# A change to a kernel

A Trainium2 kernel in raw Bass. Each change is traced through the code before it is run; then its result is given, and at the end why.

## The inputs

From the reference program:

~~~python
kernel_name = 'mk_xattn_ffn_d4_seqx_r8_a59b2f'
~~~

The reference program's inputs, by name, type and shape:

~~~text
x: float32 [32, 128, 128]
ctx_1024: float32 [32, 128, 128]
L0_xattn_Wg: float32 [128, 8]
L0_xattn_bg: float32 [8]
L0_xattn_W1: float32 [8, 128, 512]
L0_xattn_b1: float32 [8, 512]
L0_xattn_W2: float32 [8, 512, 128]
L0_xattn_b2: float32 [8, 128]
L0_ffn_centroids: float32 [8, 128]
L0_ffn_routing_bias: float32 [8]
L0_ffn_Wfc_r: float32 [8, 512, 128]
L0_ffn_Wproj_r: float32 [8, 128, 512]
L0_ffn_Wfc_sh: float32 [2, 512, 128]
L0_ffn_Wproj_sh: float32 [2, 128, 512]
L1_xattn_Wq: float32 [128, 128]
L1_xattn_bq: float32 [128]
L1_xattn_Wk: float32 [128, 128]
L1_xattn_bk: float32 [128]
L1_xattn_Wv: float32 [128, 128]
L1_xattn_bv: float32 [128]
L1_xattn_Wo: float32 [128, 128]
L1_xattn_bo: float32 [128]
L1_ffn_gate_w: float32 [8, 128]
L1_ffn_fc1_w: float32 [8, 512, 128]
L1_ffn_fc1_b: float32 [8, 1, 512]
L1_ffn_fc2_w: float32 [8, 512, 128]
L1_ffn_fc2_b: float32 [8, 1, 128]
L2_xattn_w_concat: float32 [128, 128]
L2_ffn_weight: float32 [128, 128]
L2_ffn_bias: float32 [128]
L3_xattn_Wq: float32 [16, 128, 8]
L3_xattn_Wk: float32 [16, 128, 8]
L3_xattn_Wv: float32 [16, 128, 8]
L3_xattn_Wo: float32 [128, 128]
L3_ffn_router_w: float32 [32, 128]
L3_ffn_router_bias: float32 [32]
L3_ffn_gate_w: float32 [32, 128, 128]
L3_ffn_up_w: float32 [32, 128, 128]
L3_ffn_down_w: float32 [32, 128, 128]
L3_ffn_sgate_w: float32 [512, 128]
L3_ffn_sup_w: float32 [512, 128]
L3_ffn_sdown_w: float32 [128, 512]
~~~

## The kernel

This version passes the check below. Parts that the changes do not touch are left out, as marked.

~~~python
from contextlib import ExitStack
import numpy as np
import concourse.bass as bass
from concourse import mybir
F32 = mybir.dt.float32
F32R = mybir.dt.float32r
BF16 = mybir.dt.bfloat16
F16 = mybir.dt.float16
FP8 = mybir.dt.float8e4
U32 = mybir.dt.uint32
ALU = mybir.AluOpType
ACT = mybir.ActivationFunctionType
AX = mybir.AxisListType
D = 128
TILES = 32
N = TILES * D
CH = 512
CHUNKS = N // CH
TPC = CH // D
PAIRS = CHUNKS // 2
EPS = 1e-5
EP = 40
MAXE = 36
# ... lines 24 to 30 stand in the diff
        self.sem, self.base, self.per, self.slots = sem, base, per, slots
        self.credit = per * slots
    def done(self, i):
        return i * self.per + (self.base + self.per * (1 + self.slots))
    def free(self, i):
        return i * self.per + (self.base + self.per)
class Chain:
    def __init__(self, sem):
        self.sem, self.count = sem, 0
    def __call__(self, eng, instruction):
        self.count += 1
        instruction.then_inc(self.sem, 1)
        eng.wait_ge(self.sem, self.count)
class Core:
    def __init__(self, nc, ctx):
        self.nc, self.ctx, self.counters, self.chains = nc, ctx, {}, {}
        self.passed = ctx.enter_context(nc.semaphore("s_passed"))
    def sb(self, name, shape, dt=F32, ctx=None):
        return (ctx or self.ctx).enter_context(self.nc.sbuf_tensor(name, shape, dt))
    def ps(self, name, ctx, shape=(128, CH), dt=F32):
        return ctx.enter_context(self.nc.psum_tensor(name, list(shape), dt))
    def counter(self, name, items, per=1, slots=2):
        if name not in self.counters:
            self.counters[name] = [self.ctx.enter_context(self.nc.semaphore(f"s_{name}")), 0]
        sem, base = self.counters[name]
        self.counters[name][1] += (items + slots) * per
        return Counter(sem, base, per, slots)
    def chain(self, name):
        if name not in self.chains:
            self.chains[name] = Chain(self.ctx.enter_context(self.nc.semaphore(f"s_{name}")))
        return self.chains[name]
def cols(i, n=CH):
    return bass.ds(i * n, n)
def mm3(pe, out, ah, al, bh, bl, start=True, stop=True):
    pe.matmul(out, ah, bh, start=start, stop=False)
    pe.matmul(out, ah, bl, start=False, stop=False)
# ... lines 67 to 72 stand in the diff
        stage = k.sb("ctx_stage", [128, 2, CH], F32, here)
        wr = k.sb("router_w", [D, 8], F32, here)
        br = k.sb("router_b", [128, 8], F32, here)
        ps = [k.ps(f"ps_logit{u}", here) for u in range(2)]
        loaded = k.counter("loaded", 4, 16)
# ... lines 78 to 82 left out
        made = k.chain("constants")
        block = here.enter_context(nc.Block())
        @block.sync
        def _(sp):
            sp.nop().then_inc(loaded.sem, loaded.credit)
            for a in arrived:
                sp.nop().then_inc(a.sem, a.credit)
            sp.dma_start(wr[:], router_w).then_inc(loaded.sem, 16)
            sp.dma_start(br[:], router_b.partition_broadcast(128)).then_inc(loaded.sem, 16)
            with sp.Fori(0, PAIRS) as it:
                for u in range(2):
                    c = it * 2 + u
                    sp.wait_ge(low.sem, low.free(c))
                    sp.sem_inc(k.passed, 1)
                    sp.wait_ge(scored.sem, scored.free(c))
                    sp.sem_inc(k.passed, 1)
                    sp.dma_start(stage[:, u], ctxT[:, cols(c)]).then_inc(arrived[u].sem, 16)
            sp.dma_start(k.X[:, :N // 2], x[:, :N // 2]).then_inc(loaded.sem, 16)
            sp.dma_start(k.X[:, N // 2:], x[:, N // 2:]).then_inc(loaded.sem, 16)
            sp.wait_ge(loaded.sem, loaded.done(3))
        @block.gpsimd
        def _(pool):
            made(pool, pool.memset(k.ident[:], 0.0))
# ... lines 106 to 116 stand in the diff
                dve.nop().then_inc(s.sem, s.credit)
            dve.wait_ge(loaded.sem, loaded.done(1))
            with dve.Fori(0, PAIRS) as it:
                for u in range(2):
                    c = it * 2 + u
                    dve.wait_ge(arrived[u].sem, arrived[u].done(it))
                    hi, lo = (k.context[:, cols(c, TPC), part, :] for part in range(2))
# ... lines 124 to 128 left out
                    dve.tensor_tensor(
                        logits[:, cols(c, TPC * 8)].rearrange("p (t e) -> p t e", e=8),
                        ps[u][:, :TPC * 8].rearrange("p (t e) -> p t e", e=8),
                        br[:].unsqueeze(1).to_broadcast([128, TPC, 8]), ALU.add).then_inc(kept.sem, 1)
        @block.tensor
        def _(pe):
            pe.nop().then_inc(scored.sem, scored.credit)
            pe.wait_ge(loaded.sem, loaded.done(1))
            with pe.Fori(0, PAIRS) as it:
                for u in range(2):
                    c = it * 2 + u
                    pe.wait_ge(arrived[u].sem, arrived[u].done(it))
                    pe.wait_ge(kept.sem, kept.free(c))
                    for t in range(TPC):
# ... lines 143 to 149 stand in the diff
        bst = k.sb(f"{name}_bst", [128, 2, TPC, 6], F32, here)
        agg = k.sb(f"{name}_agg", [128, 2, TPC, 2], F32, here)
        mv = k.sb(f"{name}_mv", [128, TILES * 2], F32, here)
        var = k.sb(f"{name}_var", [128, TILES], F32, here)
        std = k.sb(f"{name}_std", [128, TILES], F32, here)
        rstd = k.sb(f"{name}_rstd", [128, TILES], F32, here)
# ... lines 156 to 181 left out
        if router:
            wr_dram, br_dram, E, logits = router
# ... lines 184 to 196 left out
        loaded = k.counter("loaded", n_loads, 16) if n_loads else None
        block = here.enter_context(nc.Block())
        if n_loads:
            @block.sync
            def _(sp):
                sp.nop().then_inc(loaded.sem, loaded.credit)
                if router:
                    sp.dma_start(wr[:], wr_dram).then_inc(loaded.sem, 16)
                    if br_dram is not None:
                        sp.dma_start(br[:], br_dram.partition_broadcast(128)).then_inc(loaded.sem, 16)
                if quant:
                    sp.dma_start(wf[:], w_dram).then_inc(loaded.sem, 16)
                    sp.dma_start(bq[:], b_dram).then_inc(loaded.sem, 16)
                sp.wait_ge(loaded.sem, loaded.done(n_loads - 1))
        @block.scalar
        def _(act):
# ... lines 213 to 238 left out
        def _(pe):
# ... lines 240 to 250 left out
            if n_loads:
                pe.wait_ge(loaded.sem, loaded.done(n_loads - 1))
            if quant:
                pe.wait_ge(wquant.sem, wquant.done(0))
            with pe.Fori(0, PAIRS) as it:
# ... lines 256 to 262 left out
                for u in range(2):
                    c = it * 2 + u
                    if router:
                        pe.wait_ge(taken.sem, taken.done(c))
                        pe.wait_ge(kept.sem, kept.free(c))
                        for t in range(TPC):
                            last = pe.matmul(psl[u][:, E * t:E * t + E], xs[:, u, D * t:D * t + D], wr[:],
                                             start=True, stop=True, skip_group_check=True)
                        last.then_inc(scored.sem, 1)
                    if quant:
# ... lines 273 to 278 stand in the diff
                pool.nop().then_inc(xn_added.sem, xn_added.credit)
                with pool.Fori(0, PAIRS) as it:
                    for u in range(2):
                        c = it * 2 + u
                        pool.wait_ge(normed.sem, normed.done(c))
                        pool.tensor_tensor(k.X[:, cols(c)], k.X[:, cols(c)],
                                                        xn[:, u].rearrange("p t d -> p (t d)"), ALU.add) \
                                                            .then_inc(xn_added.sem, 1)
        @block.vector
        def _(dve):
            for s in (added, stats, merged, kept_mv, var_eps, inverted, normed, high, low, kept, wquant):
                dve.nop().then_inc(s.sem, s.credit)
            if n_loads:
                dve.wait_ge(loaded.sem, loaded.done(n_loads - 1))
# ... lines 293 to 369 left out
def finish_phase(k, out):
    nc = k.nc
    with ExitStack() as here:
# ... lines 373 to 378 left out
        block = here.enter_context(nc.Block())
        @block.scalar
        def _(act):
            act.nop().then_inc(staged.sem, staged.credit)
            with act.Fori(0, PAIRS) as it:
                for u in range(2):
                    c = it * 2 + u
                    act.wait_ge(returned.sem, returned.free(c))
                    act.sem_inc(k.passed, 1)
                    act.activation(ystage[:, u], k.Y[:, cols(c)], ACT.Copy).then_inc(staged.sem, 1)
        @block.tensor
        def _(pe):
            pe.nop().then_inc(returned.sem, returned.credit)
            with pe.Fori(0, PAIRS) as it:
                for u in range(2):
                    c = it * 2 + u
                    pe.wait_ge(staged.sem, staged.done(c))
                    pe.wait_ge(added.sem, added.free(c))
                    for t in range(TPC):
                        last = pe.transpose(psa[u][:, D * t:D * t + D], ystage[:, u, D * t:D * t + D], k.ident[:])
                    last.then_inc(returned.sem, 1)
        @block.vector
        def _(dve):
            dve.nop().then_inc(added.sem, added.credit)
            with dve.Fori(0, PAIRS) as it:
                for u in range(2):
                    c = it * 2 + u
                    dve.wait_ge(returned.sem, returned.done(c))
                    dve.tensor_tensor(k.X[:, cols(c)], k.X[:, cols(c)], psa[u][:], ALU.add).then_inc(added.sem, 1)
        @block.sync
        def _(sp):
            sp.nop().then_inc(stored.sem, stored.credit)
            with sp.Fori(0, PAIRS) as it:
                for u in range(2):
                    c = it * 2 + u
                    sp.wait_ge(added.sem, added.done(c))
                    sp.sem_inc(k.passed, 1)
                    sp.dma_start(out[:, cols(c)], k.X[:, cols(c)]).then_inc(stored.sem, 16)
            sp.wait_ge(stored.sem, stored.done(CHUNKS - 1))
def route_phase(k, name, E, top, logits, rule, shared=0, bias=None, cap=None):
    nc = k.nc
    W = TILES * E
    with ExitStack() as here:
# ... lines 422 to 430 left out
        psc = [k.ps(f"{name}_psc{u}", here, (128, CH), BF16) for u in range(2)]
        br = k.sb(f"{name}_br", [128, E], F32, here) if bias is not None else None
        loaded = k.counter("loaded", 1, 16) if bias is not None else None
# ... lines 434 to 452 left out
        block = here.enter_context(nc.Block())
# ... lines 454 to 456 left out
        def _(sp):
            if bias is not None:
                sp.nop().then_inc(loaded.sem, loaded.credit)
                sp.dma_start(br[:], bias.partition_broadcast(128)).then_inc(loaded.sem, 16)
                sp.wait_ge(loaded.sem, loaded.done(0))
        @block.gpsimd
        def _(pool):
            pool.nop().then_inc(ready.sem, ready.credit)
            for e in range(E):
                last = pool.memset(rev[:, e:e + 1], float(E - e))
            const(pool, last)
            if cap is not None:
                const(pool, pool.memset(ones[:], 1.0))
                const(pool, pool.affine_select(out=before[:], in_=ones[:], compare_op=ALU.is_gt, fill=0.0,
                                               base=0, pattern=[[1, 128]], channel_multiplier=-1))
            const(pool, pool.memset(parts[:], 0.0))
            if shared:
                const(pool, pool.memset(parts[:, :, 0, E:E + shared], 1.0))
            pool.nop().then_inc(ready.sem, 1)
        @block.scalar
        def _(act):
# ... lines 478 to 498 left out
        def _(pe):
            for s in (pturned, counted):
                pe.nop().then_inc(s.sem, s.credit)
            if cap is not None:
                pe.wait_ge(ready.sem, ready.done(0))
                pe.wait_ge(masks_ready.sem, masks_ready.done(0))
                pe.matmul(ps_in[:, :top * W], before[:], bits[:], start=True, stop=True)
                pe.matmul(ps_all[:, :top * W], ones[:], bits[:], start=True, stop=True).then_inc(counted.sem, 1)
            with pe.Fori(0, PAIRS) as it:
                for u in range(2):
                    c = it * 2 + u
                    pe.wait_ge(pstaged.sem, pstaged.done(c))
                    pe.wait_ge(pkept.sem, pkept.free(c))
                    for t in range(TPC):
                        last = pe.transpose(psc[u][:3 * EP, D * t:D * t + D], pstage[:, u, t], k.identb[:])
                    last.then_inc(pturned.sem, 1)
        @block.vector
        def _(dve):
# ... lines 517 to 560 left out
            if cap is not None:
# ... lines 562 to 565 left out
                src, dst, s = total[0], total[1], E
                while s < top * W:
                    link(dve, dve.tensor_copy(dst[:, :s], src[:, :s]))
                    link(dve, dve.tensor_tensor(dst[:, s:], src[:, s:], src[:, :top * W - s], ALU.add))
                    src, dst, s = dst, src, 2 * s
# ... lines 571 to 589 left out
def moe_phase(k, name, E, kind, w_dram, b1_dram=None, b2_dram=None):
# ... lines 591 to 595 left out
    Q = WC // 4
    HB = CH if glu else 2 * CH
# ... lines 598 to 602 left out
    with ExitStack() as here:
# ... lines 604 to 614 left out
        psc = [k.ps(f"{name}_psc{u}", here) for u in range(2)]
# ... lines 616 to 618 left out
        loaded = k.counter("loaded", 2 if b1_dram is not None else 0, 16)
# ... lines 620 to 633 left out
        block = here.enter_context(nc.Block())
        def sweep(eng, step):
            with eng.Fori(0, half - 1) as i:
                for j in range(STEPS):
                    step(i, j, False)
            for j in range(STEPS):
                step(half - 1, j, True)
# ... lines 641 to 645 left out
        def _(sp):
            sp.nop().then_inc(loaded.sem, loaded.credit)
            for a in arrived:
                sp.nop().then_inc(a.sem, a.credit)
            if b1_dram is not None:
                sp.dma_start(b1[:], b1_dram).then_inc(loaded.sem, 16)
                sp.dma_start(b2[:], b2_dram).then_inc(loaded.sem, 16)
            with sp.Fori(0, half) as i:
                for v in range(2):
                    sp.wait_ge(wsplit.sem, wsplit.free(i * 8 + (4 * v + 3)))
                    sp.sem_inc(k.passed, 1)
                    sp.dma_start(raw[:, v], w_dram[:, bass.ds(i * (2 * WC) + v * WC, WC)]) \
                        .then_inc(arrived[v].sem, 16)
        @block.gpsimd
        def _(pool):
# ... lines 661 to 664 left out
            def split(i, v, q):
                n = i * 8 + (4 * v + q)
                part = slice(q * Q, q * Q + Q)
# ... lines 668 to 675 left out
            def step(i, j, last):
# ... lines 677 to 689 left out
                pool.tensor_tensor(k.Y[:, c * CH:c * CH + CH], k.Y[:, c * CH:c * CH + CH], yt[:, j % 2],
                                              ALU.add).then_inc(summed.sem, 1)
            sweep(pool, step)
        @block.tensor
        def _(pe):
            for s in (first, second, bcast):
                pe.nop().then_inc(s.sem, s.credit)
            def up(i, j):
# ... lines 698 to 702 left out
                for p in range(PER):
# ... lines 704 to 708 left out
                    for f in range(2):
                        w = slice((2 * p + f) * D, (2 * p + f) * D + D)
                        last = mm3(pe, bank[:, f * CH:f * CH + CH], wh[:, v, w], wl[:, v, w], xh, xl)
                    last.then_inc(first.sem, 1)
            def down(i, j):
# ... lines 714 to 720 stand in the diff
                    pe.wait_ge(hsplit.sem, hsplit.done(i * (PER * STEPS) + (PER * j + p)))
                    for f in range(2 if PER == 2 else 1):
                        n = 2 * p + f
                        w = slice(W1 + n * D, W1 + n * D + D)
                        h = slice(n * CH, n * CH + CH)
# ... lines 726 to 738 left out
        def _(act):
            for s in (shared, gated) + ((hhigh,) if glu else (hidden,)):
                act.nop().then_inc(s.sem, s.credit)
            if b1_dram is not None:
                act.wait_ge(loaded.sem, loaded.done(1))
# ... lines 744 to 784 left out
        def _(dve):
# ... lines 786 to 789 left out
            def front(i, j):
# ... lines 791 to 797 left out
                for p in range(PER):
                    n = i * (PER * STEPS) + (PER * j + p)
                    part = slice(p * HB, p * HB + HB)
# ... lines 801 to 811 left out
            def weigh(i, j):
# ... lines 813 to 816 left out
                if b1_dram is not None:
                    dve.scalar_tensor_tensor(yt[:, j % 2], psy[j % 2][:],
                                                         b2[:, bass.ds(i * 2 + j // CHUNKS, 1)], share[:, j % 2],
                                                         ALU.add, ALU.mult).then_inc(weighed.sem, 1)
# ... lines 821 to 835 left out
def attention_phase(k, name, kind, w_q=None, w_k=None, w_v=None, w_o=None, b_q=None, b_k=None, b_v=None, b_o=None,
                    ctx_tok=None):
    nc = k.nc
    stable = kind == "stablemax"
    project = w_q is not None
    scale = float(np.float32(1.0) / np.float32(np.sqrt(np.float32(HD))))
    BPC = TPC
    BODY = 2 * BPC
    NB = GROUPS if stable else 2
    with ExitStack() as here:
# ... lines 846 to 852 stand in the diff
        ost = k.sb(f"{name}_ost", [128, 2, D], F32, here)
        ot = k.sb(f"{name}_ot", [128, 2, D], F32, here)
        wo = k.sb(f"{name}_wo", [D, D], F32, here)
        prob = k.Y[:].rearrange("p (s g c) -> p s g c", s=2, g=GROUPS)
        expd = k.scratch[:].rearrange("p (g c) -> p g c", g=GROUPS)
        if project:
            wraw = k.Y[:, :3 * D]
            wh = k.sb(f"{name}_wh", [D, 3 * D], F32R, here)
            wl = k.sb(f"{name}_wl", [D, 3 * D], F32R, here)
# ... lines 862 to 868 stand in the diff
        pst = [] if stable else [k.ps(f"{name}_pst{g}", here) for g in range(2)]
        pso = [k.ps(f"{name}_pso{u}", here) for u in range(2)]
        psm = k.ps(f"{name}_psm", here)
        psr = k.ps(f"{name}_psr", here)
        n_loads = (5 if stable else 1) + (3 if project else 0)
        loaded = k.counter("loaded", n_loads, 16)
        masked = [k.counter(f"masked{s}", CHUNKS, 16 * HEADS, slots=1) for s in range(2)]
        stat_in = [k.counter(f"stat_in{u}", CHUNKS // 2 * (not project), 16, slots=1) for u in range(2)]
# ... lines 877 to 883 stand in the diff
        mov_ready = k.counter("mov_ready", CHUNKS * project, slots=1)
        stat_ready = k.counter("stat_ready", CHUNKS * project)
        v_taken = k.counter("v_taken", CHUNKS * (not project), slots=1)
        score = k.counter("score", GROUPS * TILES, slots=32)
        curve = k.counter("curve", GROUPS * TILES)
        shift = k.counter("shift", GROUPS * TILES)
        exped = k.counter("exped", GROUPS * TILES)
# ... lines 891 to 896 stand in the diff
        otaken = k.counter("otaken", TILES)
        oproj = k.counter("oproj", TILES)
# ... lines 899 to 909 stand in the diff
                        chunk_piece(i, 1 + j // BPC, j % BPC)
                    item(i, j, not (last and j == BODY - 1))
            with eng.Fori(0, CHUNKS // 2 - 1) as i:
                body(i, False)
            body(CHUNKS // 2 - 1, True)
        def chunk(i, u):
            return i * 2 + u
        def batch(i, j):
            return i * BODY + j
# ... lines 919 to 921 left out
        def _(sp):
            for s in [loaded, v_in] + stat_in + masked:
                sp.nop().then_inc(s.sem, s.credit)
            if project:
                for n, w in enumerate((w_q, w_k, w_v)):
                    sp.dma_start(wraw[:, n * D:n * D + D], w).then_inc(loaded.sem, 16)
# ... lines 928 to 936 stand in the diff
                    if project:
                        sp.wait_ge(mov_ready.sem, mov_ready.done(c))
                        sp.sem_inc(k.passed, 1)
                        src = mov
                    else:
                        sp.wait_ge(score.sem, score.free(i * (2 * GROUPS * BPC) + (u * GROUPS * BPC + 15)))
                        sp.sem_inc(k.passed, 1)
                        sp.dma_start(stat[:, u].bitcast(F32), k.xn[:, :, cols(c)].bitcast(F32)) \
                            .then_inc(stat_in[u].sem, 16)
                        sp.wait_ge(v_taken.sem, v_taken.free(c))
                        sp.sem_inc(k.passed, 1)
                        sp.dma_start(vtmp[:], ctx_tok[:, cols(c)]).then_inc(v_in.sem, 16)
                        src = None
                    for half in range(2):
                        sp.wait_ge(score.sem, score.free(i * (4 * 8) + ((2 * u + half) * 8 + 23)))
                        sp.sem_inc(k.passed, 1)
                        for h in range(HEADS):
# ... lines 954 to 958 left out
                            sp.dma_start(ring[rows, half, :, :, h, :].rearrange("p b s q -> p (b s) q").bitcast(F32),
                                         rows_in.rearrange("p b s q -> p (b s) q").bitcast(F32)
                                         ).then_inc(masked[half].sem, 16)
        @block.gpsimd
# ... lines 963 to 983 stand in the diff
                if not project:
                    return
                c = chunk(i, u)
                n = i * 8 + (4 * u + q)
                pe.wait_ge(piece_out.sem, piece_out.free(n))
                if q == 3:
                    pe.wait_ge(piece_out.sem, piece_out.done(i * 8 + (4 * u + 2)))
                    for t in range(TPC):
                        last = pe.transpose(psm[:, D * t:D * t + D], vtmp[:, D * t:D * t + D], k.ident[:])
                    last.then_inc(pieces.sem, 1)
# ... lines 994 to 1000 left out
                mm3(pe, psm[:], wh[:, w], wl[:, w], xh, xl).then_inc(pieces.sem, 1)
            def scores(i, j, g):
                u, b, half = (j // BPC) % 2, j % BPC, (j // 2) % 2
                if g == 0:
                    if project:
                        pe.wait_ge(stat_ready.sem, stat_ready.done(i * 2 + j // BPC))
                    else:
                        pe.wait_ge(stat_in[u].sem, stat_in[u].done(i + j // BODY))
                    pe.wait_ge(masked[half].sem, masked[half].done(i * 2 + j // BPC))
                pe.wait_ge((probs if stable else shift).sem, (probs if stable else shift).free(group(i, j, g)))
                a = slice(b * D, b * D + D)
                m = ring[:, half, b % 2, :, 4 * g:4 * g + 4, :].rearrange("p l h q -> p l (h q)")
                mm3(pe, pss[g % NB][:], stat[:, u, 0, a], stat[:, u, 1, a], m[:, 0], m[:, 1]).then_inc(score.sem, 1)
            def tpose(i, j, g):
                n = group(i, j, g)
                pe.wait_ge(exped.sem, exped.done(n))
                pe.wait_ge(probs.sem, probs.free(n))
                for h in range(4):
# ... lines 1019 to 1038 stand in the diff
                pe.transpose(psr[:, :D], ost[:, j % 2], k.ident[:]).then_inc(oturned.sem, 1)
            def out(i, j):
                pe.wait_ge(otaken.sem, otaken.done(batch(i, j)))
                pe.matmul(psr[:, D:2 * D], ot[:, j % 2], wo[:], start=True, stop=True,
                                    skip_group_check=True).then_inc(oproj.sem, 1)
            def item(i, j, more):
                for g in range(GROUPS):
                    if more:
                        scores(i, j + 1, g)
# ... lines 1048 to 1066 stand in the diff
                act.wait_ge(loaded.sem, loaded.done(n_loads - 1))
            def chunk_piece(i, u, q):
                if q != 2 or not project:
                    return
                n = i * 8 + (4 * u + q)
                act.wait_ge(pieces.sem, pieces.done(n))
                act.wait_ge(piece_out.sem, piece_out.free(n))
                if stable:
                    act.activation(vtmp[:], psm[:], ACT.Identity, bias=bias[:, 2:3]).then_inc(piece_out.sem, 1)
                else:
                    act.activation(vtmp[:], psm[:], ACT.Copy).then_inc(piece_out.sem, 1)
            def scores(i, j, g):
                n = group(i, j, g)
                act.wait_ge(shift.sem, shift.done(n))
                if stable:
                    act.wait_ge(probs.sem, probs.free(i * (BODY * GROUPS) + (j * GROUPS + g + 2)))
                    act.activation(expd[:, g % 2], rot[:, g % 2], ACT.Ln, bias=1.0).then_inc(curve.sem, 1)
                    act.wait_ge(curve.sem, curve.done(n))
                    act.activation(expd[:, g % 2], expd[:, g % 2], ACT.Exp, scale=-1.0).then_inc(exped.sem, 1)
# ... lines 1086 to 1106 stand in the diff
        def _(dve):
# ... lines 1108 to 1136 stand in the diff
                    return
                dve.wait_ge(pieces.sem, pieces.done(n))
                if q == 0:
# ... lines 1140 to 1142 left out
                else:
                    dve.wait_ge(score.sem, score.free(i * (2 * GROUPS * BPC) + (u * GROUPS * BPC + 15)))
                    hi, lo = (stat[:, u % 2, part].rearrange("p (t q) -> p t q", q=D) for part in range(2))
                    ready = stat_ready
                src = psm[:]
                if stable:
# ... lines 1149 to 1152 left out
                    dve.tensor_scalar(ptmp, psm[:], bias[:, q:q + 1], scale if q == 0 else 1.0,
                                                    ALU.add, ALU.mult).then_inc(piece_out.sem, 1)
                    dve.wait_ge(piece_out.sem, piece_out.done(n))
                    src = ptmp
                src = src.rearrange("p (t q) -> p t q", q=D)
                m = i * 4 + (2 * u + q)
                dve.tensor_copy(hi, src).then_inc(tmp_high.sem, 1)
                dve.wait_ge(tmp_high.sem, tmp_high.done(m))
                dve.tensor_tensor(lo, src, hi.bitcast(F32), ALU.subtract).then_inc(ready.sem, 1)
                if not stable:
                    dve.wait_ge(ready.sem, ready.done(c))
                    dve.nop().then_inc(piece_out.sem, 1)
            def front(i, j, g):
                n = group(i, j, g)
                dve.wait_ge(score.sem, score.done(n))
                if stable:
                    dve.wait_ge(curve.sem, curve.free(n))
# ... lines 1170 to 1173 left out
                dve.tensor_reduce(mx[:, g % 2], s3, AX.X, ALU.max).then_inc(curve.sem, 1)
                dve.wait_ge(curve.sem, curve.done(n))
                dve.wait_ge(exped.sem, exped.free(n))
                dve.tensor_tensor(rot[:, g % 2].rearrange("p (h q) -> p h q", h=4), s3,
                                            spread(mx[:, g % 2], D), ALU.subtract).then_inc(shift.sem, 1)
            def back(i, j, g):
                dve.wait_ge(exped.sem, exped.done(group(i, j, g)))
                dve.wait_ge(values.sem, values.free(i * BODY + (j + 6)))
                dve.scalar_tensor_tensor(prob[:, j % 2, g], pss[g][:], 0.0, expd[:, g % 2],
                                                   ALU.max, ALU.add).then_inc(probs.sem, 1)
            def scores(i, j, g):
                front(i, j, g)
                if stable and g > 0:
                    back(i, j, g - 1)
                if stable and g == GROUPS - 1:
# ... lines 1189 to 1196 stand in the diff
                dve.wait_ge(oturned.sem, oturned.free(n))
                dve.tensor_tensor(ost[:, j % 2].rearrange("p (h d) -> p h d", d=HD), o[:, :, :HD],
                                            spread(rs[:, j % 2], HD), ALU.mult).then_inc(onorm.sem, 1)
            def add(i, j):
                n = batch(i, j)
                dve.wait_ge(oproj.sem, oproj.done(n))
                dve.tensor_tensor(k.X[:, cols(n, D)], k.X[:, cols(n, D)], psr[:, D:2 * D], ALU.add) \
# ... lines 1204 to 1217 stand in the diff
        k.X = k.sb("X", [128, N])
        k.Y = k.sb("Y", [128, N])
        k.xn = k.sb("xn", [128, 2, N], F32R)
# ... lines 1221 to 1241 stand in the diff
        attention_phase(k, "a2", "softmax", w_o=a["L2x_Wo"], ctx_tok=a["ctx_tok"])
# ... lines 1243 to 1249 stand in the diff
def _lay_out(v):
    v = {n: np.asarray(a) for n, a in v.items()}
    def tokens(x):
        return x.reshape(TILES, D, D).transpose(1, 0, 2).reshape(D, N)
# ... lines 1254 to 1303 left out
~~~

## The check

Each version is built for the chip and then run in the instruction-level simulator with its race detector on. The run must end, and the outputs must be finite and agree with the reference within bounds. A version can fail by a data race, a semaphore race, a deadlock, NaN or inf, wrong values, a read of memory that it has not written, or a refusal by the build. The simulator fills memory that was never written with NaN and refuses most reads of bytes that still belong to an earlier tile. The race detector takes semaphore waits and drains, with what follows from them, as order. Queue order serves between TensorE's matmuls and transposes, except in the row-tile case below; on another engine it does not order a compute instruction's write after an earlier compute instruction's read, whatever the distance. It also counts as data races, when nothing orders them, two engines on one PSUM bank and 32-partition quadrant, reads included; two matmuls from different row tiles of one tiling mode into one bank and quadrant; and two Pool instructions in which different Q7 cores both read or both write the same 16 partitions, the cores being counted from each operand's start partition. A wait on an engine's compute instruction covers its earlier compute instructions. Most reads of SBUF or PSUM bytes last written under another tensor's name are refused, padding included.

## Change 1, to the kernel above

~~~diff
--- before.py
+++ after.py
@@ -24,7 +24,8 @@
 HEADS = 16
 HD = D // HEADS
 GROUPS = HEADS // 4
-HV = HD + 1
+OCT = 8
+HR = D // OCT
 BIG = 1e30
 class Counter:
     def __init__(self, sem, base, per, slots):
@@ -67,6 +68,13 @@
     return pe.matmul(out, al, bh, start=False, stop=stop)
 def spread(ap, n):
     return ap.unsqueeze(2).to_broadcast([ap.shape[0], ap.shape[1], n])
+def make_select(k, pool):
+    made = k.chain("constants")
+    sel = k.select[:3 * EP].rearrange("p (e m) -> p e m", m=D)
+    made(pool, pool.memset(k.select[:], 0.0))
+    for part in range(3):
+        made(pool, pool.affine_select(out=sel, in_=sel, compare_op=ALU.not_equal, fill=1.0,
+                                      base=-EP * part, pattern=[[-1, MAXE], [0, D]], channel_multiplier=1))
 def setup_phase(k, x, ctxT, router_w, router_b, logits):
     nc = k.nc
     with ExitStack() as here:
@@ -106,11 +114,6 @@
             made(pool, pool.affine_select(out=k.ident[:], in_=k.ident[:], compare_op=ALU.not_equal, fill=1.0,
                                           base=0, pattern=[[-1, D]], channel_multiplier=1))
             made(pool, pool.tensor_copy(k.identb[:], k.ident[:]))
-            made(pool, pool.memset(k.select[:], 0.0))
-            sel = k.select[:].rearrange("p (e m) -> p e m", m=D)
-            for part in range(3):
-                made(pool, pool.affine_select(out=sel, in_=sel, compare_op=ALU.not_equal, fill=1.0,
-                                              base=-EP * part, pattern=[[-1, MAXE], [0, D]], channel_multiplier=1))
         @block.vector
         def _(dve):
             for s in (high, low, kept):
@@ -143,7 +146,7 @@
                         last = pe.matmul(ps[u][:, 8 * t:8 * t + 8], stage[:, u, D * t:D * t + D], wr[:],
                                          start=True, stop=True, skip_group_check=True)
                     last.then_inc(scored.sem, 1)
-def norm_phase(k, name, add_y=False, add_xn=False, router=None, quant=None):
+def norm_phase(k, name, add_y=False, add_xn=False, router=None, quant=None, new_select=False):
     nc = k.nc
     with ExitStack() as here:
         ystage = k.sb(f"{name}_ystage", [128, 2, CH], F32, here)
@@ -273,6 +276,10 @@
                         pe.wait_ge(low.sem, low.done(c))
                         pe.wait_ge(rounded.sem, rounded.free(c))
                         pe.matmul(psl[u][:], wq[:], x16[:, u], start=True, stop=True).then_inc(scored.sem, 1)
+        if new_select:
+            @block.gpsimd
+            def _(pool):
+                make_select(k, pool)
         if add_xn:
             @block.gpsimd
             def _(pool):
@@ -714,7 +721,7 @@
                 c, v = j % CHUNKS, j // CHUNKS
                 t = i * STEPS + j
                 pe.wait_ge(shared.sem, shared.free(t))
-                pe.matmul(psc[j % 2][:], k.select[:, bass.ds(i * (2 * D) + v * D, D)],
+                pe.matmul(psc[j % 2][:], k.select[:3 * EP, bass.ds(i * (2 * D) + v * D, D)],
                                     k.combT[:, c * CH:c * CH + CH], start=True, stop=True).then_inc(bcast.sem, 1)
                 pe.wait_ge(weighed.sem, weighed.free(t))
                 for p in range(PER):
@@ -846,7 +853,9 @@
         stat = k.sb(f"{name}_stat", [128, 2, 2, CH], F32R, here)
         mov = k.sb(f"{name}_mov", [128, BPC, 2, D], F32R, here) if project else None
         ring = k.sb(f"{name}_ring", [128, 2, 2, 2, HEADS, D], F32R, here)
-        vx = k.sb(f"{name}_vx", [128, 2, BPC, HEADS, HV], F32, here)
+        vx = k.sb(f"{name}_vx", [128, 2, BPC, HEADS * HD], F32, here)
+        vpad = k.select[:].bitcast(F32).rearrange("p (o h w) -> p o h w", o=2, h=OCT)
+        oraw = k.sb(f"{name}_oraw", [128, 2, 2 * D], F32, here)
         vtmp = k.sb(f"{name}_vtmp", [128, CH], F32, here)
         rot = k.sb(f"{name}_rot", [128, 2, CH], F32, here)
         rs = k.sb(f"{name}_rs", [128, 2, HEADS], F32, here)
@@ -862,7 +871,7 @@
         if stable:
             ptmp = k.scratch[:, 2 * CH:3 * CH]
             bias = k.sb(f"{name}_bias", [128, 3], F32, here)
-            bo = k.sb(f"{name}_bo", [128, D], F32, here)
+            bo = k.scratch[:, 3 * CH:3 * CH + D]
         else:
             mx = k.sb(f"{name}_mx", [128, 2, 4], F32, here)
         pss = [k.ps(f"{name}_pss{g}", here) for g in range(NB)]
@@ -877,7 +886,8 @@
         v_in = k.counter("v_in", CHUNKS * (not project), 16, slots=1)
         wh_done = k.counter("proj_w_high", int(project))
         wl_done = k.counter("proj_w_low", int(project))
-        zeroed = k.counter("zeroed", 2)
+        zeroed = k.counter("zeroed", 3)
+        half_zeroed = k.counter("half_zeroed", 1)
         pieces = k.counter("piece_product", 4 * CHUNKS * project, slots=1)
         piece_out = k.counter("piece_taken", 4 * CHUNKS * project, slots=1)
         tmp_high = k.counter("piece_high", 2 * CHUNKS * project, slots=1)
@@ -891,6 +901,10 @@
         tposed = k.counter("tposed", GROUPS * TILES * (not stable), slots=4)
         probs = k.counter("probs", GROUPS * TILES, slots=NB)
         values = k.counter("values", TILES, slots=8)
+        padded = k.counter("padded", 2 * TILES, slots=16)
+        octets = k.counter("octets", TILES, slots=1)
+        rawtaken = k.counter("rawtaken", TILES)
+        rawturned = k.counter("rawturned", TILES)
         inverse = k.counter("inverse", TILES)
         onorm = k.counter("onorm", TILES)
         oturned = k.counter("oturned", TILES)
@@ -899,11 +913,13 @@
         xadded = k.counter("xadded", TILES, slots=1)
         bo_added = k.counter("bo_added", int(stable))
         block = here.enter_context(nc.Block())
-        def sweep(eng, chunk_piece, scores, item):
+        def sweep(eng, chunk_piece, scores, item, after_first=None):
             for q in range(4):
                 chunk_piece(0, 0, q)
             for g in range(GROUPS):
                 scores(0, 0, g)
+            if after_first:
+                after_first()
             def body(i, last):
                 for j in range(BODY):
                     if not (last and j >= BPC):
@@ -928,9 +944,10 @@
             if stable:
                 for n, b in enumerate((b_q, b_k, b_v)):
                     sp.dma_start(bias[:, n:n + 1], b).then_inc(loaded.sem, 16)
-                sp.dma_start(bo[:], b_o.partition_broadcast(128)).then_inc(loaded.sem, 16)
+                sp.dma_start(bo, b_o.partition_broadcast(128)).then_inc(loaded.sem, 16)
             sp.dma_start(wo[:], w_o).then_inc(loaded.sem, 16)
-            sp.wait_ge(zeroed.sem, zeroed.done(0))
+            sp.wait_ge(zeroed.sem, zeroed.done(2))
+            sp.wait_ge(half_zeroed.sem, half_zeroed.done(0))
             with sp.Fori(0, CHUNKS // 2) as i:
                 for u in range(2):
                     c = chunk(i, u)
@@ -963,21 +980,43 @@
         def _(pool):
             pool.nop().then_inc(zeroed.sem, zeroed.credit)
             pool.nop().then_inc(bo_added.sem, bo_added.credit)
-            pool.memset(ring[:].rearrange("p s b l h q -> p (s b l h q)").bitcast(F32), 0.0).then_inc(zeroed.sem, 1)
-            pool.memset(vx[:].rearrange("p s b h v -> p (s b h v)"), 1.0).then_inc(zeroed.sem, 1)
+            pool.nop().then_inc(padded.sem, padded.credit)
+            pool.memset(vpad.rearrange("p o h w -> p (o h w)"), 0.0).then_inc(zeroed.sem, 1)
+            pool.wait_ge(zeroed.sem, zeroed.done(0))
+            pool.memset(vpad[:, :, :, HD:HD + 1], 1.0).then_inc(zeroed.sem, 1)
+            pool.memset(ring[:, 0].rearrange("p b l h q -> p (b l h q)").bitcast(F32), 0.0).then_inc(zeroed.sem, 1)
+            pool.wait_ge(zeroed.sem, zeroed.done(2))
             if stable:
                 pool.wait_ge(loaded.sem, loaded.done(n_loads - 1))
                 pool.tensor_tensor(k.X[:].rearrange("p (t d) -> p t d", d=D),
                                                 k.X[:].rearrange("p (t d) -> p t d", d=D),
-                                                bo[:].unsqueeze(1).to_broadcast([128, TILES, D]), ALU.add) \
+                                                bo.unsqueeze(1).to_broadcast([128, TILES, D]), ALU.add) \
                                                     .then_inc(bo_added.sem, 1)
+            with pool.Fori(0, CHUNKS // 2) as i:
+                for j in range(BODY):
+                    u, b = j // BPC, j % BPC
+                    if b == 0:
+                        if project:
+                            pool.wait_ge(piece_out.sem, piece_out.done(i * 8 + (4 * u + 3)))
+                        else:
+                            pool.wait_ge(v_taken.sem, v_taken.done(chunk(i, u)))
+                    for o in range(2):
+                        if o == 0:
+                            pool.wait_ge(octets.sem, octets.free(i * BODY + j))
+                        else:
+                            pool.wait_ge(values.sem, values.free(i * BODY + (j + 7)))
+                        pool.sem_inc(k.passed, 1)
+                        pool.tensor_copy(vpad[:, o, :, 0:HD],
+                                                    vx[:, u, b, o * OCT * HD:(o + 1) * OCT * HD]
+                                                    .rearrange("p (h d) -> p h d", h=OCT)).then_inc(padded.sem, 1)
         order = (0, 1) if stable else (1, 0)
         @block.tensor
         def _(pe):
-            for s in (pieces, score, tposed, values, oturned, oproj):
+            for s in (pieces, score, tposed, octets, values, rawturned, oturned, oproj):
                 pe.nop().then_inc(s.sem, s.credit)
             pe.wait_ge(loaded.sem, loaded.done(n_loads - 1))
-            pe.wait_ge(zeroed.sem, zeroed.done(1))
+            pe.wait_ge(zeroed.sem, zeroed.done(2))
+            pe.wait_ge(half_zeroed.sem, half_zeroed.done(0))
             if project:
                 pe.wait_ge(wl_done.sem, wl_done.done(0))
             def chunk_piece(i, u, q):
@@ -1019,20 +1058,27 @@
                     last = pe.transpose(pst[g % 2][:, D * h:D * h + D], expd[:, g, D * h:D * h + D], k.ident[:])
                 last.then_inc(tposed.sem, 1)
             def times_v(i, j, g):
-                u, b = j // BPC, j % BPC
                 n = batch(i, j)
+                if g % 2 == 0:
+                    pe.wait_ge(padded.sem, padded.done(i * (2 * BODY) + (2 * j + g // 2)))
                 if g == 0:
-                    if project:
-                        pe.wait_ge(piece_out.sem, piece_out.done(i * 8 + (4 * u + 3)))
-                    else:
-                        pe.wait_ge(v_taken.sem, v_taken.done(chunk(i, u)))
-                    pe.wait_ge(onorm.sem, onorm.free(n))
+                    pe.wait_ge(rawtaken.sem, rawtaken.free(n))
                 pe.wait_ge(probs.sem, probs.done(group(i, j, g)))
                 for h in range(4 * g, 4 * g + 4):
-                    last = pe.matmul(pso[j % 2][:, HV * h:HV * h + HV], prob[:, j % 2, g, D * (h % 4):D * (h % 4) + D],
-                                     vx[:, u, b, h], start=True, stop=True, skip_group_check=True)
+                    o, r = h // OCT, h % OCT
+                    window = vpad[:, o].rearrange("p h w -> p (h w)")[:, D * r:D * r + D]
+                    last = pe.matmul(pso[j % 2][:, D * o:D * o + D], window,
+                                     prob[:, j % 2, g, D * (h % 4):D * (h % 4) + D], start=r == 0, stop=r == OCT - 1)
+                if g == 1:
+                    last.then_inc(octets.sem, 1)
                 if g == GROUPS - 1:
                     last.then_inc(values.sem, 1)
+            def turn_raw(i, j):
+                pe.wait_ge(rawtaken.sem, rawtaken.done(batch(i, j)))
+                pe.wait_ge(onorm.sem, onorm.free(i * BODY + (j + 1)))
+                for o in range(2):
+                    last = pe.transpose(psr[:, 2 * D + D * o:3 * D + D * o], oraw[:, j % 2, D * o:D * o + D], k.ident[:])
+                last.then_inc(rawturned.sem, 1)
             def turn(i, j):
                 pe.wait_ge(onorm.sem, onorm.done(batch(i, j)))
                 pe.wait_ge(xadded.sem, xadded.free(batch(i, j)))
@@ -1048,19 +1094,22 @@
                     if not stable:
                         tpose(i, j, g)
                     if g == 0 and j > 0:
+                        turn_raw(i, j - 1)
+                    if g == 2 and j > 0:
                         turn(i, j - 1)
                     if g > 0:
                         times_v(i, j, g - 1)
-                    if g == 2 and j > 0:
+                    if g == 3 and j > 0:
                         out(i, j - 1)
                 times_v(i, j, GROUPS - 1)
                 if j == BODY - 1:
+                    turn_raw(i, j)
                     turn(i, j)
                     out(i, j)
             sweep(pe, chunk_piece, scores, item)
         @block.scalar
         def _(act):
-            for s in (exped, otaken) + ((curve,) if stable else (probs,)):
+            for s in (exped, rawtaken, otaken) + ((curve,) if stable else (probs,)):
                 act.nop().then_inc(s.sem, s.credit)
             if stable:
                 nc.scalar.preload_act_table_set("natural_log_exp_and_others")
@@ -1086,21 +1135,28 @@
                 else:
                     act.wait_ge(tposed.sem, tposed.free(n))
                     act.activation(expd[:, g], rot[:, g % 2], ACT.Exp, scale=scale).then_inc(exped.sem, 1)
+            def take_raw(i, j):
+                act.wait_ge(values.sem, values.done(batch(i, j)))
+                act.wait_ge(rawturned.sem, rawturned.free(batch(i, j)))
+                act.activation(oraw[:, j % 2], pso[j % 2][:, :2 * D], ACT.Copy).then_inc(rawtaken.sem, 1)
             def take(i, j):
                 act.wait_ge(oturned.sem, oturned.done(batch(i, j)))
                 act.wait_ge(oproj.sem, oproj.free(batch(i, j)))
                 act.activation(ot[:, j % 2], psr[:, :D], ACT.Copy).then_inc(otaken.sem, 1)
             def item(i, j, more):
                 for g in range(GROUPS):
+                    if g == 0 and j > 0:
+                        take_raw(i, j - 1)
                     if not stable:
                         act.wait_ge(tposed.sem, tposed.done(group(i, j, g)))
                         act.wait_ge(values.sem, values.free(i * BODY + (j + 6)))
                         act.activation(prob[:, j % 2, g], pst[g % 2][:], ACT.Copy).then_inc(probs.sem, 1)
-                    if g == 1 and j > 0:
+                    if g == 3 and j > 0:
                         take(i, j - 1)
                     if more:
                         scores(i, j + 1, g)
                 if j == BODY - 1:
+                    take_raw(i, j)
                     take(i, j)
             sweep(act, chunk_piece, scores, item)
         @block.vector
@@ -1108,29 +1164,29 @@
             for s in (wh_done, wl_done, piece_out, tmp_high, mov_ready, stat_ready, v_taken, shift, inverse,
                       onorm, xadded) + ((probs,) if stable else (curve,)):
                 dve.nop().then_inc(s.sem, s.credit)
+            dve.nop().then_inc(half_zeroed.sem, half_zeroed.credit)
+            dve.memset(ring[:, 1].rearrange("p b l h q -> p (b l h q)").bitcast(F32), 0.0) \
+                .then_inc(half_zeroed.sem, 1)
             dve.wait_ge(loaded.sem, loaded.done(n_loads - 1))
-            dve.wait_ge(zeroed.sem, zeroed.done(1))
             if project:
                 dve.tensor_copy(wh[:], wraw).then_inc(wh_done.sem, 1)
                 dve.wait_ge(wh_done.sem, wh_done.done(0))
                 dve.tensor_tensor(wl[:], wraw, wh[:].bitcast(F32), ALU.subtract).then_inc(wl_done.sem, 1)
                 dve.wait_ge(wl_done.sem, wl_done.done(0))
-            if stable:
-                dve.wait_ge(bo_added.sem, bo_added.done(0))
             def chunk_piece(i, u, q):
                 c = chunk(i, u)
                 n = i * 8 + (4 * u + q)
                 if q == 2:
                     return
                 if q == 3:
-                    dve.wait_ge(values.sem, values.free(i * (2 * BPC) + (u * BPC + 3)))
+                    dve.wait_ge(padded.sem, padded.free(i * (4 * BPC) + (2 * u * BPC + 7)))
                     if project:
                         dve.wait_ge(pieces.sem, pieces.done(n))
                         src = psm[:]
                     else:
                         dve.wait_ge(v_in.sem, v_in.done(c))
                         src = vtmp[:]
-                    ins = dve.tensor_copy(vx[:, u % 2, :, :, 0:HD], src.rearrange("p (b h d) -> p b h d", b=BPC, h=HEADS))
+                    ins = dve.tensor_copy(vx[:, u % 2], src.rearrange("p (b d) -> p b d", b=BPC))
                     ins.then_inc((piece_out if project else v_taken).sem, 1)
                     return
                 if not project:
@@ -1189,8 +1245,8 @@
                     back(i, j, g)
             def normalise(i, j):
                 n = batch(i, j)
-                dve.wait_ge(values.sem, values.done(n))
-                o = pso[j % 2][:, :HEADS * HV].rearrange("p (h v) -> p h v", v=HV)
+                dve.wait_ge(rawturned.sem, rawturned.done(n))
+                o = psr[:, 2 * D:].rearrange("p (h v) -> p h v", v=HR)
                 dve.wait_ge(onorm.sem, onorm.free(n))
                 dve.reciprocal(rs[:, j % 2], o[:, :, HD]).then_inc(inverse.sem, 1)
                 dve.wait_ge(inverse.sem, inverse.done(n))
@@ -1204,14 +1260,19 @@
                     .then_inc(xadded.sem, 1)
             def item(i, j, more):
                 for g in range(GROUPS):
+                    if more:
+                        scores(i, j + 1, g)
+                    if g == 1 and j > 0:
+                        normalise(i, j - 1)
                     if g == 3 and j > 0:
                         add(i, j - 1)
-                    if more:
-                        scores(i, j + 1, g)
-                normalise(i, j)
                 if j == BODY - 1:
+                    normalise(i, j)
                     add(i, j)
-            sweep(dve, chunk_piece, scores, item)
+            def after_first():
+                if stable:
+                    dve.wait_ge(bo_added.sem, bo_added.done(0))
+            sweep(dve, chunk_piece, scores, item, after_first)
 def network(nc, a, out):
     with ExitStack() as ctx:
         k = Core(nc, ctx)
@@ -1221,21 +1282,21 @@
         k.context = k.sb("context", [128, TILES, 2, D], F32R)
         k.scratch = k.sb("scratch", [128, N // 2])
         k.combT = k.scratch[:].bitcast(BF16)[:3 * EP, :]
-        k.select = k.sb("select", [3 * EP, MAXE * D], BF16)
+        k.select = k.sb("select", [128, MAXE * D], BF16)
         k.ident = k.sb("ident", [D, D])
         k.identb = k.sb("identb", [D, D], BF16)
         def logits(E):
             return k.scratch[:, :TILES * E]
         setup_phase(k, a["x"], a["ctxT"], a["L0x_Wg"], a["L0x_bg"], logits(8))
         route_phase(k, "r0", 8, 2, logits(8), "logits")
-        norm_phase(k, "n0")
+        norm_phase(k, "n0", new_select=True)
         moe_phase(k, "m0", 8, "relu", a["L0x_w"], a["L0x_b1"], a["L0x_b2"])
         norm_phase(k, "n1", add_y=True, add_xn=True, router=(a["L0f_cT"], None, 8, logits(8)))
         route_phase(k, "r1", 8, 2, logits(8), "sigmoid", shared=2, bias=a["L0f_rb"])
         moe_phase(k, "m1", 10, "gelu", a["L0f_w"])
         norm_phase(k, "n2", add_y=True)
         attention_phase(k, "a1", "stablemax", *(a[f"L1x_W{w}"] for w in "qkvo"), *(a[f"L1x_b{w}"] for w in "qkvo"))
-        norm_phase(k, "n3", router=(a["L1f_gT"], None, 8, logits(8)))
+        norm_phase(k, "n3", router=(a["L1f_gT"], None, 8, logits(8)), new_select=True)
         route_phase(k, "r3", 8, 2, logits(8), "softmax", cap=2 * N // 8)
         moe_phase(k, "m3", 8, "relu", a["L1f_w"], a["L1f_b1"], a["L1f_b2"])
         norm_phase(k, "n4", add_y=True)
@@ -1243,7 +1304,7 @@
         norm_phase(k, "n5", quant=(a["L2f_wT"], a["L2f_b"]))
         norm_phase(k, "n6", add_y=True)
         attention_phase(k, "a3", "softmax", *(a[f"L3x_W{w}"] for w in "qkvo"))
-        norm_phase(k, "n7", router=(a["L3f_rT"], a["L3f_rb"], 32, logits(32)))
+        norm_phase(k, "n7", router=(a["L3f_rT"], a["L3f_rb"], 32, logits(32)), new_select=True)
         route_phase(k, "r7", 32, 4, logits(32), "softmax", shared=4)
         moe_phase(k, "m7", 36, "swiglu", a["L3f_w"])
         finish_phase(k, out)
~~~

### Trace

1. Hunks in order.
- `HV` is replaced by `OCT = 8`, `HR = 16`.
- `make_select` moves the select build out of setup, onto `k.select[:120]`; `norm_phase` gains `new_select` (n0, n3, n7); the moe matmul reads `k.select[:3 * EP]`.
- `vx` becomes [128,2,4,128]; `vpad` is an F32 view of `k.select`; new `oraw`; `bo` moves into `k.scratch`.
- `zeroed` has 3 items; new counters `half_zeroed`, `padded`, `octets`, `rawtaken`, `rawturned`; `sweep` gains `after_first`.
- Pool: memsets of `vpad` and `ring[:, 0]`, and a copy loop `vx` to `vpad`.
- PE: `times_v` accumulates 8 heads into `pso[j % 2]`; `turn_raw` transposes into `psr[:, 256:512]`; item order changes.
- ACT: `take_raw`; `take` moves to g == 3.
- DVE: memset of `ring[:, 1]`, new `padded` wait, `normalise` reads `psr`, new order.
- `k.select` gets 128 partitions.

2. Counter rule, base removed: `free(i)` means item i − slots is done; `done(i)` means item i is done.

3. `vpad` shapes. A row is 36·128 BF16 = 9216 B = 2304 F32, so w = 2304/16 = 144. For one o, head h holds V at 144h..144h+7 and a one at 144h+8. Window r covers 128r..128r+127. For r = 1, 128..255 contains head 1 at offset 16; head 0 ends at 8 and head 2 starts at 288. For r = 7, 896..1023 contains head 7 at 1008, offset 112; head 6 ends at 872. Output row 16r+d, sum at 16r+8: this matches `o[:, :, HD]` with `HR = 16` after the transpose.

4. Accumulation. Octet 0 (g = 0, 1) stops before octet 1 has `start` at r = 0 in the same bank. The Trainium skill, "PSUM — Partial Sum Buffer", says the first flag clears bits and leaves data, so columns 0..127 keep their finished sums.

5. Select lifetime. a1 overwrites select; n3 rebuilds it before m3; a2 and a3 overwrite it; n7 rebuilds it before m7. m0 and m1 follow n0 with no attention between. `new_select` and `add_xn` never coincide, so one gpsimd body exists per phase. `bo` at scratch 1536..1663 lies above `ptmp` (1024..1535) and above `expd[:, g % 2]` (0..1023).

6. `zeroed`. Credit 2; memsets raise it to 3, 4, 5. `done(0)` = 3 is awaited when only the first memset has been issued, and `done(2)` = 5 needs all three. `half_zeroed.done(0)` = 3 follows the DVE memset. Both values have one source.

7. Pool loop. At o = 0, tile n: `octets.free(n)` is octet 0 of tile n−1 read. At o = 1: `values.free(n+7)` with 8 slots is tile n−1 done. PE waits `padded.done(2n + g//2)`. The DVE wait `padded.free(16i+8u+7)` for chunk c is item 8c−9, the last copy of chunk c−2 (8(c−2)+7), which shares the `vx` slot. For c = 1 the value is 16, the credit. Chunk c's `vx` is written at j = 3 or 7, before that item, and needs nothing from chunk c's tiles; no cycle. Pool touches SBUF only, operands from partition 0.

8. `pso` and `oraw`. `take_raw(n)` waits `values.done(n)`; `times_v(n, 0)` waits `rawtaken.free(n)`, tile n−2, the same bank. `oraw` is rewritten after `rawturned.free(n)`. These close.

9. `psr` is one [128,512] F32 tensor, 2 KiB per partition: one bank. It now has three PE writers (`turn_raw` 256..511, `turn` 0..127, `out` 128..255), an ACT reader (`take`) and two DVE readers (`normalise`, `add`). The check counts any two engines on one bank and quadrant as a race, and the PSUM page says to guard by bank, not by address. Each pair is tested.

10. Chain within tile n. `turn_raw(n)` → `rawturned` → `normalise(n)` → `onorm` → `turn(n)` → `oturned` → `take(n)` → `otaken` → `out(n)` → `oproj` → `add(n)`. Every link is a quoted `done` wait, so tile n is serial.

11. Across tiles: `turn_raw(n+1)` against `add(n)`. For n = 0: PE issues `out(0)` at item 1, g = 3, then `turn_raw(1)` at item 2, g = 0. DVE issues `add(0)` at item 1, g = 3, after `scores(i, 2, 3)`. `turn_raw(1)` waits `rawtaken.done(1)` and `onorm.free(i*8 + 2)`, which is `normalise(0)`, issued before `add(0)`. It has no `xadded` wait; that wait sits in `turn`, two groups later. Does another wait reach `add(0)`?

12. Stable case (a1, first attention phase). PE waits between `out(0)` and `turn_raw(1)`: `times_v(1,2)`, `times_v(1,3)` wait `probs.done` of tile 1, made by DVE in item 0. `scores(3,0)` waits `probs.free(group(3,0))` with NB = 4 slots, i.e. group (2,0), made by `back(2,0)` in DVE item 1 at g = 1, before `add(0)`. `stat_ready.done(0)` and `masked.done(0)` are older still. `rawtaken.done(1)` comes from ACT item 2, g = 0; ACT's earlier waits are `shift.done` up to (2,3) (`front(2,3)`, before `add(0)`), `probs.free`, `oturned.done(0)`, `oproj.free(0)`, `values.done(1)`. None is a DVE instruction at or after `add(0)`.

13. PE `chunk_piece` at j = 2 waits `piece_out.free(n)`, slots 1, which is piece q = 1 of chunk 1. DVE makes it in `chunk_piece` at j = 1, before item 1, so before `add(0)`. The first lines of the q ≤ 2 branch are left out; in the printed lines no path exists from `add(0)` to `turn_raw(1)`. The PE write of columns 256..511 and the DVE read of columns 128..255 of one bank, all four quadrants, stand unordered.

14. Middle trip, j = 5: `turn_raw(5)` at item 6 against `add(4)` at DVE item 5, g = 3; `scores(7,0)` reaches `back(6,0)` only, the same gap. Last tile of a body: `turn_raw(7)` follows `times_v(7,3)` and `out(6)`; `add(6)` ends DVE item 7; `values.done(7)` depends on probs from DVE item 6. Unordered again. In the softmax phases `shift.free(group(3,0))` reaches `front(2,2)`, also before `add(0)`.

15. Other `psr` pairs. `take(n)` against `turn_raw(n+1)`: `out(n)` waits `otaken.done(n)` earlier on PE. `add(n)` against `turn(n+1)`: `xadded.free`, slots 1. `take(n+1)` follows `turn(n+1)`, hence `add(n)`. These close.

16. Deadlock test on the new order. PE item 1: `turn(0)` at g = 2 needs `normalise(0)`, DVE item 1 after `scores(2,1)`, which needs PE `scores(2,1)` (issued at g = 1) and ACT `exped(2,0)` (ACT g = 0). `out(0)` needs `take(0)` at ACT g = 3, after ACT `scores(2,2)`, needing DVE `front(2,2)`, which follows `normalise(0)`. All producers are issued earlier; no cycle.

17. Remaining. `bo_added` is awaited in `after_first`, before any `add` writes X. Space: `vx` falls 4608 → 4096 B, `bo` frees 512 B, `oraw` adds 2048 B: +1024 B in a1, +1536 B elsewhere; the total is not formed here. Select's extra partitions cost nothing per row.

18. Weighing. Layout, counters and order hold. The missing order between `add(n)` and `turn_raw(n+1)` on the `psr` bank is present on every schedule from tile 1 of a1. A build refusal for space would come earlier, but no printed line shows it. The forecast is a data race, a PSUM bank conflict on `psr`.

Verdict before the run: it fails with a data race (chance of passing: 6 in 100).

### Result

The version failed with a data race.

~~~text
PsumBankConflict: PSUM bank conflict (core 0): PE WRITE(a1_psr) and the earlier DVE READ(a1_psr) both use PSUM bank 7, partitions 0-31, and nothing orders them: the earlier instruction is DVE instruction #1244 and engine PE is only synchronized with DVE instructions through #1241.
Prior Instruction I-9263 : DVE TensorTensor out=[dt.float32@X_set:R[DVE_tmp_9268][[4096, 128], [1, 128]]] in=[dt.float32@X_set:R[DVE_tmp_9268][[4096, 128], [1, 128]], dt.float32@a1_psr_set+128:[[512, 128], [1, 128]]] op=AluOpType.add  update:S[s_xadded]++1
Current Instruction I-7660 :  PE Matmult wait:S[s_onorm]>=R[PE_tmp_7584] out=[dt.float32@a1_psr_set+256:[[512, 128], [1, 128]]] in=[dt.float32@ident_set:[[128, 128], [1, 128]], dt.float32@a1_oraw_set+256:[[512, 128], [1, 128]]] start_tensor_calc=True stop_tensor_calc=True is_transpose=True tile_size=(128, 128) tile_position=(0, 0) 
~~~

## Trying a fix

Step 11 found this: DVE #1244, which reads `a1_psr` from column 128, is `add`; the PE write at column 256 is `turn_raw`, its source offset 256 marking odd `j`. PE knows DVE only through #1241. `turn_raw` must await the preceding tile's `xadded`.

~~~diff
--- before.py
+++ after.py
@@ -1077,4 +1077,5 @@
                 pe.wait_ge(rawtaken.sem, rawtaken.done(batch(i, j)))
                 pe.wait_ge(onorm.sem, onorm.free(i * BODY + (j + 1)))
+                pe.wait_ge(xadded.sem, xadded.free(batch(i, j)))
                 for o in range(2):
                     last = pe.transpose(psr[:, 2 * D + D * o:3 * D + D * o], oraw[:, j % 2, D * o:D * o + D], k.ident[:])
~~~

With one slot, `xadded.free(n)` means `add(n-1)` is done, so the bank is free before `turn_raw(n)`. No cycle arises: `add(n-1)` needs `out(n-1)` and the scores of tile n+1, all issued by PE in item n, before `turn_raw(n)`. Counts and space stay as they were. The remaining risk is a second fault that the early stop in a1 hid, in a left-out line or a later phase; a pass is likely. Chance of passing: 87 in 100.

The patched version passed the check.

The pass confirms that the `xadded` wait in `turn_raw` cures the fault, with space and the later phases also accepted; the patched version was not run on a chip. The forecast's "all issued by PE in item n" is false where tile n opens a trip: PE issued the preceding tile's `out` at the end of the previous trip's last item, and `add(n-1)` there follows only the scores up to tile n. No cycle follows.

## Why change 1 failed

The rule comes from the check and the Trainium skill's "PSUM — Partial Sum Buffer": two engines on one bank and quadrant need an order, disjoint columns included. Before the change `turn` was a tile's first `psr` write, and its `xadded.free` protected the bank. A chip is exposed too: that page says an overlap raises `PSUM_COLLISION` and mostly gives the reader wrong data (not run).

The trace in hindsight. Steps 11 to 13 decided it. Some details are false or missing, and none changes the verdict. Step 7 has the `vx` of every chunk written at j = 3 or 7, but `sweep` writes that of chunk 0 before the first trip. Step 12 puts `times_v(1,2)` between `out(0)` and `turn_raw(1)`, but at g = 3 PE issues it before `out(0)`; only `times_v(1,3)` lies between. Its list of ACT's waits also leaves out `piece_out.free` in ACT's `chunk_piece` at j = 2, which reaches the same DVE piece as in step 13, older than `add(0)`. Step 14 says that `add(6)` ends DVE item 7, but `normalise(7)` and `add(7)` follow it there.

Step 13 had to leave open the lines of `chunk_piece` that are not printed; the failing run shows that they hold no order that covers the pair. Step 14's softmax remark follows from the 2 slots of `shift` and its printed increment in `front`; the message confirms only a1, and the pass of the patched version does not test that remark. Step 17's space doubt is settled: the build accepted the kernel.

To carry over. When a change adds a TensorE write into spare columns of a PSUM tile that other engines already read, check that its own wait, or a chain of other waits, orders this write after every earlier access by another engine to the same bank and quadrant. A guard that stood on the old first writer no longer covers a writer issued ahead of it.
